# A change to a kernel

A Trainium2 kernel in Tile for eight cores. Each change is traced through the code before it is run; then its result is given, and at the end why.

## The inputs

From the reference program:

~~~python
kernel_name = 'mk_macaron_d1_jaxref_r8_cd50b3'
~~~

The reference program's inputs, by name, type and shape, before any split over the cores:

~~~text
L0_attn_x: bfloat16 [8, 512, 128]
L0_attn_time_mix_k: bfloat16 [1, 1, 128]
L0_attn_time_mix_v: bfloat16 [1, 1, 128]
L0_attn_time_mix_r: bfloat16 [1, 1, 128]
L0_attn_time_decay: bfloat16 [128]
L0_attn_time_first: bfloat16 [128]
L0_attn_Wk: bfloat16 [128, 128]
L0_attn_Wv: bfloat16 [128, 128]
L0_attn_Wr: bfloat16 [128, 128]
L0_attn_Wo: bfloat16 [128, 128]
L0_ffn_gate_w: bfloat16 [128, 8]
L0_ffn_w1: bfloat16 [8, 128, 512]
L0_ffn_w3: bfloat16 [8, 128, 512]
L0_ffn_w2: bfloat16 [8, 512, 128]
~~~

## The kernel

This version passes the check below. Parts that the changes do not touch are left out, as marked.

~~~python
import math
from contextlib import ExitStack
from concourse import mybir
F32 = mybir.dt.float32
F16 = mybir.dt.float16
BF16 = mybir.dt.bfloat16
ALU = mybir.AluOpType
ACT = mybir.ActivationFunctionType
P = 128
E = 8
H = 256
S = 512
SWITCH = 1283
RING = 6
LIMIT = 128.0
CUTS = ((0, 4), (4, 7), (7, 8))
COPIED = ()
GAP = 100
MARGIN = 0
DELTA = ()
STAGE = {"R1": [-3619, -1612], "E1": [5151, -2050], "A": [6162, 308], "R2": [6000, 8552], "E2": [3856, -1517], "W": [1689]}
def input_shard_spec():
    return {"L0_attn_x": (("core_a", "core_b", "hbm"), None, None)}
class Bank:
    def __init__(self, plan, tag, shape, dtype):
        self.plan, self.tag, self.shape, self.dtype = plan, tag, shape, dtype
        self.users = 0
        self.left = 0
        self.turn = plan.made.get(tag, 0)
        plan.made[tag] = self.turn + 1
        self.slot = None
        self.tile = None
    def __call__(self):
        if self.tile is None:
            self.tile = self.plan.pools[self.tag].tile(self.shape, self.dtype, name=self.tag)
        return self.tile
class Op:
    def __init__(self, options, deps, banks, tset, idx):
        self.options, self.deps, self.banks, self.tset, self.idx = options, deps, banks, tset, idx
        self.succ = []
        self.prio = 0
        self.end = None
        self.eng = None
class Plan:
    def __init__(self, slots):
        self.slots = slots
        self.pools = {}
        self.made = {}
        self.bias = 0
        self.ops = []
        self.writer = {}
        self.readers = {}
    def bank(self, tag, shape, dtype=F32):
        return Bank(self, tag, shape, dtype)
    def op(self, options, reads=(), writes=(), banks=(), tset=None, bias=0):
        deps = set()
        keys_r = [("bank", id(k)) if isinstance(k, Bank) else k for k in reads]
        keys_w = [("bank", id(k)) if isinstance(k, Bank) else k for k in writes]
        bk = {k for k in list(reads) + list(writes) if isinstance(k, Bank)}
        o = Op(options, None, bk, tset, len(self.ops))
        o.bias = bias + self.bias
        for k in keys_r:
            deps.update(self.writer.get(k, []))
        for k in keys_w:
            deps.update(self.readers.get(k, []))
            if not (isinstance(k, tuple) and k[0] == "+"):
                deps.update(self.writer.get(k, []))
        for k in keys_r:
            self.readers.setdefault(k, []).append(o)
        for k in keys_w:
            if isinstance(k, tuple) and k[0] == "bank" and self.writer.get(k) and not self.readers.get(k) and "PE" in options:
                self.writer[k] = self.writer[k] + [o]
            else:
                self.writer[k] = [o]
            self.readers[k] = []
        deps.discard(o)
        o.deps = deps
        for d in deps:
            d.succ.append(o)
        for b in bk:
            b.users += 1
        self.ops.append(o)
        return o
    LAT = {"SP": 100, "PE": 200, "ACT": 165, "DVE": 145, "POOL": 150, "DMA": 0}
    def latency(self, a, b):
        if a == b == "PE":
            return 0
        return self.LAT[a]
    def schedule(self):
# ... lines 90 to 104 left out
        while ready:
# ... lines 106 to 141 left out
            hold = [q for q in cands if q[0] <= tmin + GAP and q[2] == now[2] and q[1].prio > now[1].prio + MARGIN]
            s, o, e, c, f = max(hold, key=lambda q: (q[1].prio, -q[1].idx)) if hold else now
            o.eng = e
            o.end = s + c
            o.start = s
            free[e] = o.end
            if e == "ACT" and o.tset and tset not in o.tset:
                tset = o.tset[0]
                f = lambda f=f, t=tset: (self.preload(t), f())
            for b in o.banks:
                if b.slot is None:
                    i = min((x, i) for i, x in enumerate(slot_free[b.tag]) if x is not None)[1]
                    b.slot = i
                    if b.tag in turns:
                        turns[b.tag] += 1
                    slot_free[b.tag][i] = None
                b.left -= 1
                b.used[e] = o.end
                b.last = max(getattr(b, "last", 0), o.end + 200)
                if b.left == 0:
                    slot_free[b.tag][b.slot] = b.last
            order.append((o.start, len(order), o, f))
            ready.remove(o)
            for n in o.succ:
                todo[n] -= 1
                if todo[n] == 0:
                    ready.append(n)
        assert len(order) == len(self.ops)
        return order
    def emit(self):
        for o, d in zip(self.ops, DELTA):
            o.bias = d
        order = self.schedule()
        second = min(o.start for o in self.writer["r10xp0"])
        FILL = ((500, 9000), (second - 9000, second + 500))
        self.total = max(o.end for _, _, o, _ in order)
        last = 0
        fill = None
        for _, _, o, f in order:
            if o.eng == "PE":
                span = [w for w in FILL if w[0] <= o.start <= w[1]]
                n = int((o.start - max(last, span[0][0]) - 50) / 110) if span else 0
                if n > 0:
                    if fill is not span[0]:
                        fill = span[0]
                        spare = self.pools["y"].tile([P, 512], F32, name="y")
                    self.warm(spare, n)
                last = o.end
            f()
def kernel(tc, ins, outs):
    nc = tc.nc
    out = outs[0]
    plan = Plan({"g": 6, "y": 1, "c": 1})
    op = plan.op
    def preload(t):
        if t == "lnexp":
            nc.scalar.preload_act_table_set("natural_log_exp_and_others")
        else:
            nc.scalar.preload_act_table(ACT.Silu)
    plan.preload = preload
    with ExitStack() as ctx:
# ... lines 203 to 207 left out
        def sb(name, shape, dtype=F32):
            return const.tile(shape, dtype, name=name)
        def tmp(name, shape, dtype=F32):
            return scratch.tile(shape, dtype, name=name)
        def dve(cols, rate=1.0, ptr=0):
            return 66 + cols / 0.96 / rate + 60 * ptr
        def act(cols, psum=True, ptr=0):
            return (50 if psum else 93) + cols * 0.833 + 93 * ptr
        def pool(cols):
            return 250 + cols * 1.67
        def pe(*cols):
            return sum(max(25, c / 1.95 + 2.5) for c in cols)
        def copy_opts(n, o, i, psum=True, rate=1.0, engines=("ACT", "DVE")):
            d = {}
            if "ACT" in engines:
                d["ACT"] = (act(n, psum), lambda: nc.scalar.copy(out=o(), in_=i()))
            if "DVE" in engines:
                d["DVE"] = (dve(n, rate), lambda: nc.vector.tensor_copy(out=o(), in_=i()))
            return d
        def tt(n, o, i0, i1, alu, engines=("DVE", "POOL"), rate=1.0):
            d = {}
            if "DVE" in engines:
                d["DVE"] = (dve(n, rate), lambda: nc.vector.tensor_tensor(out=o(), in0=i0(), in1=i1(), op=alu))
            if "POOL" in engines:
                d["POOL"] = (pool(n), lambda: nc.gpsimd.tensor_tensor(out=o(), in0=i0(), in1=i1(), op=alu))
            return d
        def load(t, key, f):
            op({"DMA": (0, f)}, writes=[key])
            plan.ops[-1].options = {"DMA": (0, f)}
            plan.ops[-1].arrive = t
# ... lines 238 to 247 left out
        nc.sync.dma_start(out=xb[:, 1], in_=xv[:, 1])
        small = [(vecs[:, 3 + i:4 + i], ins["L0_attn_" + n][:].rearrange("(p o) -> p o", o=1)) for i, n in enumerate(("time_decay", "time_first"))]
        small += [(vecs[:, i:i + 1], ins["L0_attn_" + n][0, 0, :].rearrange("(p o) -> p o", o=1)) for i, n in enumerate(("time_mix_k", "time_mix_v", "time_mix_r"))]
        small += [(wqs[:, i, :], ins["L0_attn_" + n][:, :]) for i, n in enumerate(("Wk", "Wv", "Wr", "Wo"))]
        small = iter(small)
        for lo, hi in ((0, 1), (1, 2), (2, 4), (4, 6), (6, 8)):
            for to, src in ((w1[:, lo:hi, :], ins["L0_ffn_w1"][lo:hi].rearrange("e d f -> d e f")),
                            (w3[:, lo:hi, :], ins["L0_ffn_w3"][lo:hi].rearrange("e d f -> d e f")),
                            (w2[:, lo:hi, :, :], ins["L0_ffn_w2"][lo:hi].rearrange("e (p j) d -> p e j d", j=4))):
                nc.sync.dma_start(out=to, in_=src)
                if lo > 1:
                    nxt = next(small)
                    nc.sync.dma_start(out=nxt[0], in_=nxt[1])
        def arrives(key, t):
            op({"DMA": (t, lambda: None)}, reads=["dma"], writes=[key, "dma"])
        arrives("x0", 2300)
        arrives("gw", 350)
        arrives("x1", 350)
        for keys, t in ((("a0",), 600), (("b0",), 400), (("c0",), 400), (("a1",), 400), (("b1",), 400), (("c1",), 400)):
            arrives(keys[0], t)
        for e in (2, 4, 6):
            for k in "abc":
                arrives("%s%d" % (k, e), 830 if e == 2 or (e == 4 and k in "ab") else 930)
                arrives("%s%d" % (k, e + 1), 0)
            if e == 4:
                arrives("vecs", 0)
        arrives("wq", 200)
        op({"SP": (11500, lambda: None)})
        onb = sb("onb", [P, P], BF16)
        idb = sb("idb", [P, P], BF16)
        ones = sb("ones", [P, P], F16)
        nhalf = sb("nhalf", [P, 2])
        upper = sb("upper", [P, P], F16)
        iu = sb("iu", [P, P], F16)
        up = tmp("up", [P, P, E], F16)
        down = tmp("down", [P, P, E], F16)
        idh = sb("idh", [P, P], F16)
        idf = sb("idf", [P, P])
        idn = sb("idn", [P, P], F16)
        natural = sb("natural", [P, 1])
        dum = sb("dum", [P, 1])
        xT2 = sb("xT2", [P, S + 1], F16)
        pp = sb("pp", [P, S + 1])
# ... lines 291 to 293 left out
        def constants():
            nc.vector.memset(nhalf[:], -0.5)
            nc.gpsimd.memset(onb[:], 1.0)
            nc.vector.memset(ones[:], 1.0)
            nc.scalar.activation(out=dum[:], in_=nhalf[:, 0:1], func=ACT.Silu)
            nc.gpsimd.affine_select(out=idb[:], in_=onb[:], compare_op=ALU.is_equal, fill=0.0, base=0, pattern=[[-1, P]], channel_multiplier=1)
            nc.gpsimd.iota(iu[:], pattern=[[1, P]], base=1, channel_multiplier=0, allow_small_or_imprecise_dtypes=True)
            nc.gpsimd.affine_select(out=upper[:], in_=ones[:], compare_op=ALU.is_ge, fill=0.0, base=0, pattern=[[1, P]], channel_multiplier=-1)
            nc.vector.tensor_copy(out=up[:, 0:64, :], in_=iu[:, 0:64].unsqueeze(2).to_broadcast([P, 64, E]))
            nc.gpsimd.affine_select(out=idh[:], in_=ones[:], compare_op=ALU.is_equal, fill=0.0, base=0, pattern=[[-1, P]], channel_multiplier=1)
            nc.gpsimd.tensor_copy(out=idf[:], in_=idh[:])
            nc.gpsimd.iota(idn[:], pattern=[[-1, P]], base=P, channel_multiplier=0, allow_small_or_imprecise_dtypes=True)
            nc.vector.memset(natural[:], math.e)
# ... lines 307 to 312 left out
        def warm(t, count):
            for _ in range(count):
                nc.tensor.matmul(t[:, 0:P], lhsT=ones[:], rhs=ones[:], start=True, stop=True)
        plan.warm = warm
        gc = sb("gc", [P, E])
        ghl = sb("ghl", [P, 2, E], F16)
        gps = plan.bank("g", [P, 512])
        op({"PE": (25, lambda: nc.tensor.matmul(gps()[:, 0:E], lhsT=ones[:], rhs=gw[:], start=True, stop=True))}, ["gw"], [gps])
        op({"DVE": (77, lambda: nc.vector.scalar_tensor_tensor(out=gc[:], in0=gps()[:, 0:E], scalar=-1.0 / P, in1=gw[:], op0=ALU.mult, op1=ALU.add))}, [gps], ["gc"])
        op({"DVE": (73, lambda: nc.vector.tensor_copy(out=ghl[:, 0, :], in_=gc[:]))}, ["gc"], ["ghi"])
        op({"DVE": (77, lambda: nc.vector.tensor_tensor(out=ghl[:, 1, :], in0=gc[:], in1=ghl[:, 0, :], op=ALU.subtract))}, ["gc", "ghi"], ["ghl"])
        vf = sb("vf", [P, 5])
        vm = sb("vm", [P, 3])
# ... lines 326 to 328 left out
        def attn_weights():
            op({"DVE": (71, lambda: nc.vector.tensor_copy(out=vf[:], in_=vecs[:]))}, ["vecs"], ["vf"])
            op({"DVE": (71, lambda: nc.vector.tensor_scalar(out=vm[:], in0=vf[:, 0:3], scalar1=-1.0, scalar2=1.0, op0=ALU.mult, op1=ALU.add))}, ["vf"], ["vm"])
            op({"POOL": (505, lambda: nc.gpsimd.tensor_tensor(out=wdec[:, 0:1], in0=natural[:], in1=vf[:, 3:4], op=ALU.pow))}, ["vf"], ["wd0"])
            op({"DVE": (70, lambda: nc.vector.tensor_scalar(out=wdec[:, 1:2], in0=wdec[:, 0:1], scalar1=-1.0, scalar2=None, op0=ALU.mult))}, ["wd0"], ["wdec"])
            op({"DVE": (70, lambda: nc.vector.tensor_tensor(out=wdec[:, 2:3], in0=wdec[:, 1:2], in1=vf[:, 4:5], op=ALU.add))}, ["wdec", "vf"], ["wu"])
            wps = plan.bank("g", [P, 4, P], BF16)
            def tr():
                for i in range(4):
                    nc.tensor.transpose(wps()[:, i, :], wqs[:, i, :], idb[:])
            op({"PE": (pe(P, P, P, P), tr)}, ["wq"], [wps])
            for i in range(3):
                for k, sv in ((0, vf), (1, vm)):
                    def mk(i=i, k=k, sv=sv):
                        return {
                            "DVE": (195, lambda: nc.vector.tensor_scalar(out=wmix[:, i, k, :], in0=wps()[:, i, :], scalar1=sv[:, i:i + 1], scalar2=None, op0=ALU.mult)),
                            "ACT": (act(P, True, 1), lambda: nc.scalar.activation(out=wmix[:, i, k, :], in_=wps()[:, i, :], func=ACT.Copy, scale=sv[:, i:i + 1])),
                        }
                    op(mk(), [wps, "vf", "vm"], ["wmix%d%d" % (i, k)])
            op(copy_opts(P, lambda: woT[:], lambda: wps()[:, 3, :]), [wps], ["woT"])
            op({"POOL": (550, lambda: nc.gpsimd.tensor_copy(out=up[:, 64:P, :], in_=iu[:, 64:P].unsqueeze(2).to_broadcast([P, P - 64, E])))}, ["consts"], ["up2"], bias=-20000)
            op({"POOL": (980, lambda: nc.gpsimd.tensor_copy(out=down[:], in_=idn[:].unsqueeze(2).to_broadcast([P, P, E])))}, ["consts"], ["down"], bias=-20000)
        def layernorm(xin, keys, n, split):
            xn = tmp(n + "xn", [P, 2, P], F16)
            st = sb(n + "st", [P, 2, 6])
            mv = sb(n + "mv", [P, 2, 2])
            ve = sb(n + "ve", [P, 2])
            rstd = sb(n + "rstd", [P, 2])
            for j in range(2):
                op({"DVE": (202, lambda j=j: nc.vector.bn_stats(out=st[:, j, :], in_=xin[:, j, :]))}, [keys[j]], [n + "st%d" % j])
                op({"DVE": (75, lambda j=j: nc.vector.bn_aggr(out=mv[:, j, :], in_=st[:, j, :]))}, [n + "st%d" % j], [n + "mv%d" % j])
            op({"DVE": (70, lambda: nc.vector.tensor_scalar(out=ve[:], in0=mv[:, :, 1], scalar1=1e-5, scalar2=None, op0=ALU.add))}, [n + "mv0", n + "mv1"], [n + "ve"])
            op({"POOL": (664, lambda: nc.gpsimd.tensor_tensor(out=rstd[:], in0=ve[:], in1=nhalf[:], op=ALU.pow))}, [n + "ve"], [n + "rstd"])
            def scaled(j):
                return {"DVE": (240, lambda: nc.vector.tensor_scalar(out=xn[:, j, :], in0=xin[:, j, :], scalar1=mv[:, j, 0:1], scalar2=rstd[:, j:j + 1], op0=ALU.subtract, op1=ALU.mult))}
            op(scaled(0), [keys[0], n + "rstd", n + "mv0"], [n + "xn0"])
            if split:
                nm = sb(n + "nm", [P, 1])
                op({"DVE": (70, lambda: nc.vector.scalar_tensor_tensor(out=nm[:], in0=mv[:, 1, 0:1], scalar=-1.0, in1=rstd[:, 1:2], op0=ALU.mult, op1=ALU.mult))}, [n + "mv1", n + "rstd"], [n + "nm"])
                op({"ACT": (386, lambda: nc.scalar.activation(out=xn[:, 1, :], in_=xin[:, 1, :], func=ACT.Identity, scale=rstd[:, 1:2], bias=nm[:, 0:1]))}, [keys[1], n + "rstd", n + "nm"], [n + "xn1"])
            else:
                op(scaled(1), [keys[1], n + "rstd", n + "mv1"], [n + "xn1"])
            return xn, rstd
        counts = sb("counts", [P, 4, 2, E])
        def transposes(src, keys, ident, dt, n, oap, passes=1):
            tp = plan.bank("g", [P, 2, P], dt)
            def tr():
                for j in range(2):
                    nc.tensor.transpose(tp()[:, j, :], src[:, j, :], ident[:])
            op({"PE": (passes * pe(P, P), tr)}, keys + ["consts"], [tp])
            op(copy_opts(H, oap, lambda: tp()[:], engines=("ACT", "DVE") if passes > 1 else ("ACT",)), [tp], [n])
        def route(h, second, xin, keys):
            n = "r%d%d" % (second, h)
            g = 2 * second + h
            xT = tmp(n + "xT", [P, 2, P], F32 if second else BF16)
            xn, rstd = layernorm(xin, keys, n, second)
            if second:
                transposes(xin, list(keys), idf, F32, n + "xT", lambda: xT[:], 4)
            else:
                transposes(xin, list(keys), idb, BF16, n + "xT", lambda: xT[:])
            lp = plan.bank("g", [P, 512])
            def logits():
                for j in range(2):
                    o = lp()[:, j * E:(j + 1) * E]
                    if second:
                        nc.tensor.matmul(o, lhsT=xT[:, j, :], rhs=gc[:], start=True, stop=True)
                    else:
                        nc.tensor.matmul(o, lhsT=xT[:, j, :], rhs=ghl[:, 0, :], start=True, stop=False)
                        nc.tensor.matmul(o, lhsT=xT[:, j, :], rhs=ghl[:, 1, :], start=False, stop=True)
            op({"PE": (220 if second else 110, logits)}, [n + "xT", "ghl"], [lp])
            def lg():
                return lp()[:, 0:2 * E].rearrange("p (j e) -> p j e", j=2)
            mx = sb(n + "mx", [P, 2, 8])
            M = sb(n + "M", [P, 2, E], F16)
            M2 = M[:].rearrange("p j e -> p (j e)")
            rk = sb(n + "rk", [P, 2, E], F16)
            def maxes():
                for j in range(2):
                    nc.vector.max(out=mx[:, j, :], in_=lg()[:, j, :])
            op({"DVE": (146, maxes)}, [lp], [n + "mx"])
            op({"DVE": (85, lambda: nc.vector.tensor_tensor(out=M[:], in0=lg(), in1=mx[:, :, 1:2].to_broadcast([P, 2, E]), op=ALU.is_ge))}, [lp, n + "mx"], [n + "M"])
            hs = sb(n + "hs", [P, 2, 1])
            z = sb(n + "z", [P, 2, E])
            op({"DVE": (71, lambda: nc.vector.tensor_tensor(out=hs[:], in0=mx[:, :, 0:1], in1=mx[:, :, 1:2], op=ALU.add))}, [n + "mx"], [n + "hs"])
            op({"DVE": (85, lambda: nc.vector.scalar_tensor_tensor(out=z[:], in0=hs[:].to_broadcast([P, 2, E]), scalar=-0.5, in1=lg(), op0=ALU.mult, op1=ALU.add))}, [lp, n + "hs"], [n + "z"])
            rp = plan.bank("g", [P, 512])
            def ranks():
                nc.tensor.matmul(rp()[:, 0:16], lhsT=upper[:], rhs=M2, start=True, stop=True)
                nc.tensor.matmul(rp()[:, 16:32], lhsT=ones[:], rhs=M2, start=True, stop=True)
            op({"PE": (50, ranks)}, [n + "M"], [rp])
            op({"DVE": (85, lambda: nc.vector.tensor_tensor(out=rk[:].rearrange("p j e -> p (j e)"), in0=rp()[:, 0:16], in1=M2, op=ALU.mult))}, [rp], [n + "rk"])
            op({"ACT": (64, lambda: nc.scalar.copy(out=counts[:, g], in_=rp()[:, 16:32].rearrange("p (j e) -> p j e", j=2)))}, [rp], [n + "cnt"])
            W = 128 if second else 64
            Pm = tmp(n + "Pm", [P, 2, W, E], F16)
            Wm = tmp(n + "Wm", [P, 2, E, P], F16) if second else tmp(n + "Wm", [P, E, 2, 64], F16)
            win = [slice(0, 96), slice(32, 128)] if second else [slice(0, 64), slice(0, 64)]
            N = 96 if second else 64
            for j in range(2):
                io = down if (second and j) else up
                op(tt(N * E, lambda j=j: Pm[:, j, win[j], :], lambda io=io, j=j: io[:, win[j], :], lambda j=j: rk[:, j:j + 1, :].to_broadcast([P, N, E]), ALU.is_equal, ("DVE",), 2.0), [n + "rk", "consts"] + (["up2", "down"] if second else []), [n + "Pm%d" % j])
            if second:
                def clear():
                    for j in range(2):
                        nc.gpsimd.memset(Wm[:, j, :, slice(96, 128) if j == 0 else slice(0, 32)], 0.0)
                op({"POOL": (490, clear)}, ["down", "up2"], ["wz" + n], bias=-20000)
            zr = sb(n + "zr", [P, 2, E])
# ... lines 435 to 443 left out
                    def disp(xp=xp, k=k):
                        part = xp()[:, 32:64, :] if k == 0 else xp()[:, 0:32, :]
                        prt = slice(32, 64) if k == 0 else slice(64, 96)
                        nc.tensor.matmul(xp()[:], lhsT=xn[:, k, :], rhs=Pm[:, k, 64 * k:64 * k + 64, :], start=True, stop=False)
                        nc.tensor.matmul(part, lhsT=xn[:, 1 - k, :], rhs=Pm[:, 1 - k, prt, :], start=False, stop=True)
                    op({"PE": (pe(512, 256), disp)}, [n + "xn0", n + "xn1", n + "Pm0", n + "Pm1"], [xp])
                else:
                    op({"PE": (pe(512), lambda xp=xp, k=k: nc.tensor.matmul(xp()[:], lhsT=xn[:, k, :], rhs=Pm[:, k], start=True, stop=True))}, [n + "xn%d" % k, n + "Pm%d" % k], [xp])
                op(copy_opts(512, lambda k=k: xpT[:, :, 64 * k:64 * k + 64], lambda xp=xp: xp()[:].rearrange("p c e -> p e c")), [xp], [n + "xp%d" % k])
            for j in range(2):
                for q in range(2):
                    def weigh(j=j, es=slice(4 * q, 4 * q + 4)):
                        o = Wm[:, j, es, win[j]] if second else Wm[:, es, j, :]
                        nc.gpsimd.tensor_tensor(out=o, in0=Pm[:, j, win[j], es].rearrange("p c e -> p e c"), in1=wt[:, j, es].unsqueeze(2).to_broadcast([P, 4, N]), op=ALU.mult)
# ... lines 458 to 466 left out
        class Experts:
            def __init__(self, h, second, n, xpT, Wm, xin, inkeys, store, outkeys):
                self.h, self.second, self.n, self.xpT, self.Wm, self.xin, self.store = h, second, n, xpT, Wm, xin, store
                self.inkeys, self.outkeys = inkeys, outkeys
                self.tag = "c" if h else "y"
                self.ys = tmp(n + "ys", [P, E, P], F16)
                self.pt = tmp(n + "pt", [P, 1 + second, E, P], F16)
            def weights(self, j):
                src = self.Wm[:, j].rearrange("p e c -> p (e c)") if self.second else self.Wm[:].rearrange("p e j c -> p (e j c)")
                rd = [self.n + "Wm%d%d" % (i, q) for i in ([j] if self.second else [0, 1]) for q in range(2)]
                op({"SP": (2700, lambda: nc.sync.dma_start_transpose(out=self.pt[:, j], in_=src))}, rd, [self.n + "pt%d" % j])
            def expert(self, e):
# ... lines 479 to 488 left out
                s, hh = ring[ks], ring[kh]
                def mm(t, w):
                    for f in range(4):
                        nc.tensor.matmul(t()[:, f, :], lhsT=w[:, e, f::4], rhs=self.xpT[:, e, :], start=True, stop=True)
                def my():
                    for f in range(4):
                        nc.tensor.matmul(y()[:, e - lo, :], lhsT=hh[:, f, :], rhs=w2[:, e, f, :], start=(f == 0), stop=(f == 3))
                rd = [n + "xp0", n + "xp1"]
                op({"PE": (pe(P, P, P, P), lambda: mm(a, w1))}, rd + ["a%d" % e], [a, "hold" + kh])
                op({"PE": (pe(P, P, P, P), lambda: mm(b, w3))}, rd + ["b%d" % e], [b])
                op({"ACT": (478, lambda: nc.scalar.activation(out=s[:], in_=a()[:], func=ACT.Silu))}, [a], [ks], tset=("silu",))
                if e in COPIED:
                    bs = ring["b%d" % self.h]
                    op(copy_opts(512, lambda: bs[:], lambda: b()[:], engines=("ACT",)), [b], ["b%d" % self.h])
                    op(tt(512, lambda: hh[:], lambda: s[:], lambda: bs[:], ALU.mult, ("POOL",)), ["b%d" % self.h, ks], [kh])
                else:
                    op({"DVE": (602, lambda: nc.vector.tensor_tensor(out=hh[:], in0=s[:], in1=b()[:], op=ALU.mult))}, [b, ks], [kh])
                op({"PE": (pe(P, P, P, P), my)}, [kh, "hold" + kh, "c%d" % e], [y])
                if e == hi - 1:
                    op(copy_opts(P * (hi - lo), lambda: self.ys[:, lo:hi, :], lambda: y()[:, 0:hi - lo, :]), [y], [n + "ys%d" % grp])
            def combine(self):
                n = self.n
                if self.second:
                    acc = plan.bank("c", [P, 2, P])
                    for g, (lo, hi) in enumerate(CUTS):
                        def mm(lo=lo, hi=hi):
                            for j in range(2):
                                for e in range(lo, hi):
                                    nc.tensor.matmul(acc()[:, j, :], lhsT=self.pt[:, j, e, :], rhs=self.ys[:, e, :], start=(e == 0 and j == 0), stop=(e == E - 1), skip_group_check=True)
                        op({"PE": (pe(*[P] * (2 * (hi - lo))), mm)}, [n + "pt0", n + "pt1", n + "ys%d" % g] + ([n + "acc%d" % (g - 1)] if g else []), [acc, n + "acc%d" % g])
                    op({"DVE": (335, lambda: nc.vector.tensor_tensor(out=self.store, in0=self.xin, in1=acc()[:], op=ALU.add))}, [acc] + self.inkeys, self.outkeys)
                else:
                    for j in range(2):
                        acc = plan.bank("y" if j else "c", [P, 512])
                        cuts = ((0, 8, 0),) if j else [(lo, hi, g) for g, (lo, hi) in enumerate(CUTS)]
                        for g, (lo, hi, q) in enumerate(cuts):
                            def mm(lo=lo, hi=hi, j=j, acc=acc):
                                for e in range(lo, hi):
                                    r = slice(64 * j, 64 * j + 64)
                                    nc.tensor.matmul(acc()[:, 0:P], lhsT=self.pt[r, 0, e, :], rhs=self.ys[r, e, :], start=(e == 0), stop=(e == E - 1))
                            ysk = [n + "ys%d" % i for i in range(len(CUTS))] if j else [n + "ys%d" % q]
                            op({"PE": (pe(*[P] * (hi - lo)), mm)}, [n + "pt0"] + ysk + ([n + "acc%d" % (g - 1)] if g else []), [acc] + ([] if j else [n + "acc%d" % g]))
                        op({"DVE": (202, lambda acc=acc, j=j: nc.vector.tensor_tensor(out=self.store[:, j, :], in0=self.xin[:, j, :], in1=acc()[:, 0:P], op=ALU.add))}, [acc, self.inkeys[j]], [self.outkeys[j]])
        def attention(h, xin, inkeys, outkeys):
            n = "at%d" % h
            o = H * h
            cur = slice(o + 1, o + H + 1)
            prv = slice(o, o + H)
            last = ["at%d" % (h - 1)] if h else []
            xn, _ = layernorm(xin, inkeys, n, True)
            transposes(xn, [n + "xn0", n + "xn1"], idh, F16, n + "xT", lambda: xT2[:, cur].rearrange("p (t j) -> p j t", j=2))
            kb = plan.bank("g", [P, 512])
            vr = plan.bank("g", [P, 2, H])
            def proj(i):
                t = vr()[:, i - 1, :] if i else kb()[:, 0:H]
                nc.tensor.matmul(t, lhsT=wmix[:, i, 0, :], rhs=xT2[:, cur], start=True, stop=False)
                nc.tensor.matmul(t, lhsT=wmix[:, i, 1, :], rhs=xT2[:, prv], start=False, stop=True)
            xk = [n + "xT"] + [q + "xT" for q in last]
            op({"PE": (2 * pe(H), lambda: proj(0))}, xk + ["wmix00", "wmix01"], [kb])
            op({"PE": (4 * pe(H), lambda: (proj(1), proj(2)))}, xk + ["wmix10", "wmix11", "wmix20", "wmix21"], [vr])
            v = tmp(n + "v", [P, H], F16)
            w = wdec[:, 1:2]
            lk = lambda s: [q + s for q in last]
            op({"DVE": (643, lambda: nc.vector.tensor_tensor_scan(out=pp[:, cur], data0=w.to_broadcast([P, H]), data1=kb()[:, 0:H], initial=pp[:, o:o + 1], op0=ALU.add, op1=ALU.max))}, [kb, "wdec"] + lk("pp"), [n + "pp"])
            ex = tmp(n + "ex", [P, 5, H])
            e0 = tmp(n + "e0", [P, H])
            ee = tmp(n + "ee", [P, 3, H], F16)
            sg = tmp(n + "sg", [P, H])
            df = tmp(n + "df", [P, H])
            op({"DVE": (396, lambda: nc.vector.scalar_tensor_tensor(out=df[:], in0=pp[:, prv], scalar=vf[:, 4:5], in1=kb()[:, 0:H], op0=ALU.subtract, op1=ALU.subtract))}, [kb, "vf", n + "pp"] + lk("pp"), [n + "df"])
            op({"ACT": (357, lambda: nc.scalar.activation(out=ex[:, 4, :], in_=vr()[:, 1, :], func=ACT.Relu, bias=thirty[:, 0:1])),
                "DVE": (333, lambda: nc.vector.tensor_scalar(out=ex[:, 4, :], in0=vr()[:, 1, :], scalar1=30.0, scalar2=0.0, op0=ALU.add, op1=ALU.max))}, [vr], [n + "ex4"])
            op(copy_opts(H, lambda: v[:], lambda: vr()[:, 0, :]), [vr], [n + "v"])
            def clip(i, add, alu):
                def f(eng):
                    if add:
                        return eng.tensor_scalar(out=ex[:, i, :], in0=df[:], scalar1=wdec[:, 2:3], scalar2=0.0, op0=ALU.add, op1=alu)
                    return eng.tensor_scalar(out=ex[:, i, :], in0=df[:], scalar1=0.0, scalar2=None, op0=alu)
                d = {"DVE": (260 if add else 200, lambda: f(nc.vector))}
                if not add:
                    d["POOL"] = (600, lambda: f(nc.gpsimd))
                if alu == ALU.max:
                    if add:
                        d["ACT"] = (400, lambda: nc.scalar.activation(out=ex[:, i, :], in_=df[:], func=ACT.Relu, bias=wdec[:, 2:3]))
                    else:
                        d["ACT"] = (307, lambda: nc.scalar.activation(out=ex[:, i, :], in_=df[:], func=ACT.Relu))
                op(d, [n + "df"] + (["wu"] if add else []), [n + "ex%d" % i])
            clip(0, True, ALU.min)
            clip(1, True, ALU.max)
            clip(2, False, ALU.min)
            clip(3, False, ALU.max)
            op({"ACT": (95, lambda: nc.scalar.activation(out=dum[:], in_=vf[:, 4:5], func=ACT.Exp, scale=0.0))}, [n + "v", "vf"], [n + "dum"], tset=("lnexp",))
            dst = [e0[:], ee[:, 0, :], ee[:, 1, :], ee[:, 2, :]]
            for i in range(4):
                op({"ACT": (307, lambda i=i: nc.scalar.activation(out=dst[i], in_=ex[:, i, :], func=ACT.Exp, scale=1.0 if i in (0, 2) else -1.0))}, [n + "ex%d" % i], [n + "ee%d" % i], tset=("lnexp",))
            op({"ACT": (400, lambda: nc.scalar.activation(out=sg[:], in_=ex[:, 4, :], func=ACT.Exp, scale=-1.0, bias=thirty[:, 0:1]))}, [n + "ex4"], [n + "sg"], tset=("lnexp",))
            e2v = tmp(n + "e2v", [P, 2, H], F16)
            den = tmp(n + "den", [P, 2, H], F16)
# ... lines 587 to 589 left out
            def tt2(*a):
                return tt(H, *a, rate=2.0)
            op({"DVE": (643, lambda: nc.vector.tensor_tensor_scan(out=bb[:, cur], data0=e0[:], data1=ee[:, 0, :], initial=bb[:, o:o + 1], op0=ALU.mult, op1=ALU.add))}, [n + "ee0", n + "ee1"] + lk("bb"), [n + "bb"])
            op(tt2(lambda: e2v[:, 0, :], lambda: ee[:, 0, :], lambda: v[:], ALU.mult), [n + "ee1", n + "v"], [n + "e2v"])
            op(tt2(lambda: e2v[:, 1, :], lambda: ee[:, 2, :], lambda: v[:], ALU.mult), [n + "ee3", n + "v"], [n + "e3v"])
            op(tt2(lambda: den[:, 0, :], lambda: ee[:, 1, :], lambda: bb[:, prv], ALU.mult), [n + "ee2", n + "bb"] + lk("bb"), [n + "d0"])
            op({"DVE": (643, lambda: nc.vector.tensor_tensor_scan(out=aa[:, cur], data0=e0[:], data1=e2v[:, 0, :], initial=aa[:, o:o + 1], op0=ALU.mult, op1=ALU.add))}, [n + "ee0", n + "e2v"] + lk("aa"), [n + "aa"])
            op(tt2(lambda: den[:, 1, :], lambda: den[:, 0, :], lambda: ee[:, 2, :], ALU.add), [n + "ee3", n + "d0"], [n + "d1"])
            op({"DVE": (333, lambda: nc.vector.scalar_tensor_tensor(out=dn2[:, 0, :], in0=sg[:], scalar=1.0, in1=den[:, 1, :], op0=ALU.add, op1=ALU.mult))}, [n + "d1", n + "sg"], [n + "ds"])
            op(tt2(lambda: num[:, 0, :], lambda: ee[:, 1, :], lambda: aa[:, prv], ALU.mult), [n + "ee2", n + "aa"] + lk("aa"), [n + "n0"])
            op({"ACT": (307, lambda: nc.scalar.activation(out=dn2[:, 1, :], in_=dn2[:, 0, :], func=ACT.Ln))}, [n + "ds"], [n + "ld"], tset=("lnexp",))
            op({"ACT": (307, lambda: nc.scalar.activation(out=inv[:], in_=dn2[:, 1, :], func=ACT.Exp, scale=-1.0))}, [n + "ld"], [n + "d2"], tset=("lnexp",))
            op(tt2(lambda: num[:, 1, :], lambda: num[:, 0, :], lambda: e2v[:, 1, :], ALU.add), [n + "n0", n + "e3v"], [n + "n1"])
            rw = tmp(n + "rw", [P, H], F16)
            op(tt2(lambda: rw[:], lambda: num[:, 1, :], lambda: inv[:], ALU.mult), [n + "n1", n + "d2"], [n + "rw"])
            ao = plan.bank("g", [P, 512])
            def proj_out():
                for j in range(2):
                    nc.tensor.matmul(ao()[:, P * j:P * j + P], lhsT=rw[:, j::2], rhs=woT[:], start=True, stop=True)
            op({"PE": (pe(P, P), proj_out)}, [n + "rw", "woT"], [ao])
            x2 = sb(n + "x2", [P, 2, P])
            for j in range(2):
                op({"DVE": (202, lambda j=j: nc.vector.tensor_tensor(out=x2[:, j, :], in0=xin[:, j, :], in1=ao()[:, P * j:P * j + P], op=ALU.add))}, [ao, inkeys[j]], [outkeys[j]])
            return x2
        x1 = sb("x1t", [P, 2, 2, P])
        sent = [sb("sent0", [P, H + 16], BF16), sb("sent1", [P, H], BF16)]
        mine = [t[:, 0:H].rearrange("p (j d) -> p j d", j=2) for t in sent]
        nc.vector.memset(sent[0][:, H:H + 16], 0.0)
        kx = [["x0", "x0"], ["x1", "x1"]]
        k1 = [["p10", "p11"], ["p12", "p13"]]
        k2 = [["q10", "q11"], ["q12", "q13"]]
        k3 = [["o10", "o11"], ["o12", "o13"]]
        E1, E2, x2 = [], [], []
        for h in range(2):
            plan.bias = STAGE["R1"][h]
            E1.append(Experts(h, 0, *route(h, 0, xb[:, h], kx[h]), xb[:, h], kx[h], x1[:, h], k1[h]))
        plan.bias = STAGE["W"][0]
        attn_weights()
        for h in range(2):
            plan.bias = STAGE["E1"][h]
            E1[h].weights(0)
            for e in range(E):
                E1[h].expert(e)
            E1[h].combine()
        for h in range(2):
            plan.bias = STAGE["A"][h]
            x2.append(attention(h, x1[:, h], k1[h], k2[h]))
            plan.bias = STAGE["R2"][h]
            E2.append(Experts(h, 1, *route(h, 1, x2[h], k2[h]), x2[h], k2[h], mine[h], k3[h]))
        for h in range(2):
            plan.bias = STAGE["E2"][h]
            E2[h].weights(0)
            E2[h].weights(1)
            for e in range(E):
                E2[h].expert(e)
            E2[h].combine()
        chk = sb("chk", [P, 80])
        cmx = sb("cmx", [P, 1])
        plan.bias = -4000
        op({"POOL": (220, lambda: nc.gpsimd.tensor_scalar(out=chk[:, 0:32].rearrange("p (g j e) -> p g j e", g=2, j=2), in0=counts[:, 0:2], scalar1=2.0, scalar2=None, op0=ALU.mult))}, ["r00cnt", "r01cnt"], ["chk0"])
        op({"POOL": (220, lambda: nc.gpsimd.tensor_tensor(out=chk[:, 32:48].rearrange("p (g e) -> p g e", g=2), in0=counts[:, 2:4, 0, :], in1=counts[:, 2:4, 1, :], op=ALU.add))}, ["r10cnt", "r11cnt"], ["chk1"])
        op({"POOL": (220, lambda: nc.gpsimd.tensor_scalar(out=chk[:, 48:80].rearrange("p (g j e) -> p g j e", g=2, j=2), in0=counts[:, 2:4], scalar1=32.0, scalar2=None, op0=ALU.add))}, ["r10cnt", "r11cnt"], ["chk2"])
        op({"DVE": (150, lambda: nc.vector.tensor_reduce(out=cmx[:], in_=chk[:], op=ALU.max, axis=mybir.AxisListType.X))}, ["chk0", "chk1", "chk2"], ["cmx"])
        op({"DVE": (70, lambda: nc.vector.tensor_scalar(out=sent[0][:, H:H + 1], in0=cmx[:], scalar1=LIMIT, scalar2=None, op0=ALU.is_gt))}, ["cmx"], ["flag"])
        plan.bias = 0
        with tc.manual_schedule():
            constants()
# ... lines 657 to 659 left out
        ov = out[:, :, :].rearrange("r (h p j) d -> p h r (j d)", h=2, p=P)
        def store(h, src):
            for i, eng in enumerate((nc.sync, nc.scalar)):
                eng.dma_start(out=ov[:, h, 4 * i:4 * i + 4], in_=src[:, 4 * i:4 * i + 4, 0:H])
        fmax = sb("fmax", [1, 1])
        fint = sb("fint", [1, 1], mybir.dt.int32)
        with tc.collective(replica_groups=[list(range(8))], shared_outs=[e[:] for e in every], sems=2) as cc:
            for h in range(2):
                cc.remote_dma_broadcast_einops(every[h][:], sent[h][:], remote_sem=cc.sems[h], repeat="R p f -> S p R f")
# ... lines 669 to 676 left out
        with tc.If(over > 0):
            def bank(shape, dtype=F32, tag="g"):
                return plan.pools[tag].tile(shape, dtype, name=tag)
            def norm(xin, xn):
                st = work.tile([P, 4, 6], F32, name="dst")
                mv = work.tile([P, 4, 2], F32, name="dmv")
# ... lines 683 to 685 left out
                ve = work.tile([P, 4], F32, name="dve_")
                nc.vector.tensor_scalar(out=ve[:], in0=mv[:, :, 1], scalar1=1e-5, scalar2=None, op0=ALU.add)
                rstd = work.tile([P, 4], F32, name="drstd")
# ... lines 689 to 691 left out
                return rstd
            def flip(src, dst, ident, dt, timed=False):
                tp = bank([P, 4, P], dt)
                for c in range(4):
                    nc.tensor.transpose(tp[:, c, :], src[:, c, :], ident[:])
                if timed:
                    nc.scalar.copy(out=dst.rearrange("p (h t j) -> p h j t", h=2, j=2), in_=tp[:].rearrange("p (h j) t -> p h j t", h=2))
                else:
                    nc.scalar.copy(out=dst, in_=tp[:].rearrange("p c t -> p (c t)"))
            def dense(x, xn, xT, second):
                if second:
                    xg = xT
                else:
                    xg = work.tile([P, S], BF16, name="dxg")
# ... lines 706 to 709 left out
                lg = work.tile([P, 4, E], F32, name="dlg")
# ... lines 711 to 719 left out
                mx = work.tile([P, 4, 8], F32, name="dmx")
                for c in range(4):
                    nc.vector.max(out=mx[:, c, :], in_=lg[:, c, :])
                hs = work.tile([P, 4, 1], F32, name="dhs")
                nc.vector.tensor_tensor(out=hs[:], in0=mx[:, :, 0:1], in1=mx[:, :, 1:2], op=ALU.add)
                wi = work.tile([P, 4, E], F32, name="dwi")
# ... lines 726 to 730 left out
                top = work.tile([P, 4, E], F32, name="dtop")
                nc.vector.tensor_tensor(out=top[:], in0=lg[:], in1=mx[:, :, 1:2].to_broadcast([P, 4, E]), op=ALU.is_ge)
                nc.vector.tensor_tensor(out=wi[:], in0=wi[:], in1=top[:], op=ALU.mult)
                for e in range(E):
                    hh = work.tile([P, 4, S], F16, name="dh")
                    for f in range(4):
# ... lines 737 to 740 left out
                        s = work.tile([P, S], F16, name="ds")
# ... lines 742 to 749 left out
            x = work.tile([P, 4, P], F32, name="dx")
            xn = work.tile([P, 4, P], F16, name="dxn")
            xT = work.tile([P, S], F16, name="dxT")
# ... lines 753 to 760 left out
            big = work.tile([P, 7, S], F32, name="dbig")
# ... lines 762 to 781 left out
            rw = work.tile([P, S], F16, name="drw")
# ... lines 783 to 789 left out
            last = work.tile([P, 2, H], BF16, name="dlast")
            nc.vector.tensor_copy(out=last[:].rearrange("p h (j d) -> p (h j) d", j=2), in_=x[:])
            got = [work.tile([P, 8, H], BF16, name="dgot%d" % h) for h in range(2)]
# ... lines 793 to 798 left out
~~~

## The check

Each version is built for the chip and then run in the instruction-level simulator with its race detector on. The run must end, and the outputs must be finite and agree with the reference within bounds. A version can fail by a data race, a semaphore race, a deadlock, NaN or inf, wrong values, a read of memory that it has not written, or a refusal by the build. The simulator fills memory that was never written with NaN and refuses most reads of bytes that still belong to an earlier tile. Tile gives a tile its slot at its first write; tiles of one tag take their slots in the order in which the code first writes them, while other ready work may be reordered; a deadlock over slots is found when the kernel is built.

## Change 1, to the kernel above

~~~diff
--- before.py
+++ after.py
@@ -173,7 +173,8 @@
             o.bias = d
         order = self.schedule()
         second = min(o.start for o in self.writer["r10xp0"])
-        FILL = ((500, 9000), (second - 9000, second + 500))
+        idle = max(o.end for k in ("p12",) for o in self.writer[k])
+        FILL = ((500, 9000), (idle + 300, second + 500))
         self.total = max(o.end for _, _, o, _ in order)
         last = 0
         fill = None
@@ -272,7 +273,7 @@
             if e == 4:
                 arrives("vecs", 0)
         arrives("wq", 200)
-        op({"SP": (11500, lambda: None)})
+        op({"SP": (11800, lambda: None)})
         onb = sb("onb", [P, P], BF16)
         idb = sb("idb", [P, P], BF16)
         ones = sb("ones", [P, P], F16)
@@ -348,24 +349,29 @@
             op(copy_opts(P, lambda: woT[:], lambda: wps()[:, 3, :]), [wps], ["woT"])
             op({"POOL": (550, lambda: nc.gpsimd.tensor_copy(out=up[:, 64:P, :], in_=iu[:, 64:P].unsqueeze(2).to_broadcast([P, P - 64, E])))}, ["consts"], ["up2"], bias=-20000)
             op({"POOL": (980, lambda: nc.gpsimd.tensor_copy(out=down[:], in_=idn[:].unsqueeze(2).to_broadcast([P, P, E])))}, ["consts"], ["down"], bias=-20000)
-        def layernorm(xin, keys, n, split):
+        def layernorm(xin, keys, n, split, bank=None):
+            if bank is not None:
+                src = lambda j: bank()[:, j, :]
+                keys = [bank, bank]
+            else:
+                src = lambda j: xin[:, j, :]
             xn = tmp(n + "xn", [P, 2, P], F16)
             st = sb(n + "st", [P, 2, 6])
             mv = sb(n + "mv", [P, 2, 2])
             ve = sb(n + "ve", [P, 2])
             rstd = sb(n + "rstd", [P, 2])
             for j in range(2):
-                op({"DVE": (202, lambda j=j: nc.vector.bn_stats(out=st[:, j, :], in_=xin[:, j, :]))}, [keys[j]], [n + "st%d" % j])
+                op({"DVE": (202, lambda j=j: nc.vector.bn_stats(out=st[:, j, :], in_=src(j)))}, [keys[j]], [n + "st%d" % j])
                 op({"DVE": (75, lambda j=j: nc.vector.bn_aggr(out=mv[:, j, :], in_=st[:, j, :]))}, [n + "st%d" % j], [n + "mv%d" % j])
             op({"DVE": (70, lambda: nc.vector.tensor_scalar(out=ve[:], in0=mv[:, :, 1], scalar1=1e-5, scalar2=None, op0=ALU.add))}, [n + "mv0", n + "mv1"], [n + "ve"])
             op({"POOL": (664, lambda: nc.gpsimd.tensor_tensor(out=rstd[:], in0=ve[:], in1=nhalf[:], op=ALU.pow))}, [n + "ve"], [n + "rstd"])
             def scaled(j):
-                return {"DVE": (240, lambda: nc.vector.tensor_scalar(out=xn[:, j, :], in0=xin[:, j, :], scalar1=mv[:, j, 0:1], scalar2=rstd[:, j:j + 1], op0=ALU.subtract, op1=ALU.mult))}
+                return {"DVE": (240, lambda: nc.vector.tensor_scalar(out=xn[:, j, :], in0=src(j), scalar1=mv[:, j, 0:1], scalar2=rstd[:, j:j + 1], op0=ALU.subtract, op1=ALU.mult))}
             op(scaled(0), [keys[0], n + "rstd", n + "mv0"], [n + "xn0"])
             if split:
                 nm = sb(n + "nm", [P, 1])
                 op({"DVE": (70, lambda: nc.vector.scalar_tensor_tensor(out=nm[:], in0=mv[:, 1, 0:1], scalar=-1.0, in1=rstd[:, 1:2], op0=ALU.mult, op1=ALU.mult))}, [n + "mv1", n + "rstd"], [n + "nm"])
-                op({"ACT": (386, lambda: nc.scalar.activation(out=xn[:, 1, :], in_=xin[:, 1, :], func=ACT.Identity, scale=rstd[:, 1:2], bias=nm[:, 0:1]))}, [keys[1], n + "rstd", n + "nm"], [n + "xn1"])
+                op({"ACT": (386, lambda: nc.scalar.activation(out=xn[:, 1, :], in_=src(1), func=ACT.Identity, scale=rstd[:, 1:2], bias=nm[:, 0:1]))}, [keys[1], n + "rstd", n + "nm"], [n + "xn1"])
             else:
                 op(scaled(1), [keys[1], n + "rstd", n + "mv1"], [n + "xn1"])
             return xn, rstd
@@ -383,7 +389,7 @@
             xT = tmp(n + "xT", [P, 2, P], F32 if second else BF16)
             xn, rstd = layernorm(xin, keys, n, second)
             if second:
-                transposes(xin, list(keys), idf, F32, n + "xT", lambda: xT[:], 4)
+                transposes(xin, list(keys), idf, F32, n + "xT", lambda: xT[:], 2)
             else:
                 transposes(xin, list(keys), idb, BF16, n + "xT", lambda: xT[:])
             lp = plan.bank("g", [P, 512])
@@ -395,7 +401,7 @@
                     else:
                         nc.tensor.matmul(o, lhsT=xT[:, j, :], rhs=ghl[:, 0, :], start=True, stop=False)
                         nc.tensor.matmul(o, lhsT=xT[:, j, :], rhs=ghl[:, 1, :], start=False, stop=True)
-            op({"PE": (220 if second else 110, logits)}, [n + "xT", "ghl"], [lp])
+            op({"PE": (500 if second else 110, logits)}, [n + "xT", "ghl"], [lp])
             def lg():
                 return lp()[:, 0:2 * E].rearrange("p (j e) -> p j e", j=2)
             mx = sb(n + "mx", [P, 2, 8])
@@ -518,24 +524,26 @@
                         op({"PE": (pe(*[P] * (2 * (hi - lo))), mm)}, [n + "pt0", n + "pt1", n + "ys%d" % g] + ([n + "acc%d" % (g - 1)] if g else []), [acc, n + "acc%d" % g])
                     op({"DVE": (335, lambda: nc.vector.tensor_tensor(out=self.store, in0=self.xin, in1=acc()[:], op=ALU.add))}, [acc] + self.inkeys, self.outkeys)
                 else:
-                    for j in range(2):
-                        acc = plan.bank("y" if j else "c", [P, 512])
-                        cuts = ((0, 8, 0),) if j else [(lo, hi, g) for g, (lo, hi) in enumerate(CUTS)]
-                        for g, (lo, hi, q) in enumerate(cuts):
-                            def mm(lo=lo, hi=hi, j=j, acc=acc):
+                    acc = self.acc = plan.bank("c", [P, 2, P])
+                    def residual():
+                        for j in range(2):
+                            nc.tensor.matmul(acc()[:, j, :], lhsT=idb[:], rhs=self.xin[:, j, :], start=(j == 0), stop=False, skip_group_check=True)
+                    op({"PE": (pe(P, P), residual)}, [self.inkeys[0], "consts"], [acc, n + "acc-1"])
+                    for g, (lo, hi) in enumerate(CUTS):
+                        def mm(lo=lo, hi=hi):
+                            for j in range(2):
+                                r = slice(64 * j, 64 * j + 64)
                                 for e in range(lo, hi):
-                                    r = slice(64 * j, 64 * j + 64)
-                                    nc.tensor.matmul(acc()[:, 0:P], lhsT=self.pt[r, 0, e, :], rhs=self.ys[r, e, :], start=(e == 0), stop=(e == E - 1))
-                            ysk = [n + "ys%d" % i for i in range(len(CUTS))] if j else [n + "ys%d" % q]
-                            op({"PE": (pe(*[P] * (hi - lo)), mm)}, [n + "pt0"] + ysk + ([n + "acc%d" % (g - 1)] if g else []), [acc] + ([] if j else [n + "acc%d" % g]))
-                        op({"DVE": (202, lambda acc=acc, j=j: nc.vector.tensor_tensor(out=self.store[:, j, :], in0=self.xin[:, j, :], in1=acc()[:, 0:P], op=ALU.add))}, [acc, self.inkeys[j]], [self.outkeys[j]])
-        def attention(h, xin, inkeys, outkeys):
+                                    nc.tensor.matmul(acc()[:, j, :], lhsT=self.pt[r, 0, e, :], rhs=self.ys[r, e, :], start=False, stop=(e == E - 1), skip_group_check=True)
+                        op({"PE": (pe(*[P] * (2 * (hi - lo))), mm)}, [n + "pt0", n + "ys%d" % g, n + "acc%d" % (g - 1)], [acc, n + "acc%d" % g])
+                    op(copy_opts(H, lambda: self.store, lambda: acc()[:]), [acc], [self.outkeys[0]])
+        def attention(h, xin, inkeys, outkeys, bank):
             n = "at%d" % h
             o = H * h
             cur = slice(o + 1, o + H + 1)
             prv = slice(o, o + H)
             last = ["at%d" % (h - 1)] if h else []
-            xn, _ = layernorm(xin, inkeys, n, True)
+            xn, _ = layernorm(None, None, n, True, bank)
             transposes(xn, [n + "xn0", n + "xn1"], idh, F16, n + "xT", lambda: xT2[:, cur].rearrange("p (t j) -> p j t", j=2))
             kb = plan.bank("g", [P, 512])
             vr = plan.bank("g", [P, 2, H])
@@ -608,16 +616,15 @@
                     nc.tensor.matmul(ao()[:, P * j:P * j + P], lhsT=rw[:, j::2], rhs=woT[:], start=True, stop=True)
             op({"PE": (pe(P, P), proj_out)}, [n + "rw", "woT"], [ao])
             x2 = sb(n + "x2", [P, 2, P])
-            for j in range(2):
-                op({"DVE": (202, lambda j=j: nc.vector.tensor_tensor(out=x2[:, j, :], in0=xin[:, j, :], in1=ao()[:, P * j:P * j + P], op=ALU.add))}, [ao, inkeys[j]], [outkeys[j]])
+            op({"DVE": (335, lambda: nc.vector.tensor_tensor(out=x2[:].rearrange("p j d -> p (j d)"), in0=xin.rearrange("p j d -> p (j d)"), in1=ao()[:, 0:H], op=ALU.add))}, [ao, inkeys[0]], [outkeys[0]])
             return x2
         x1 = sb("x1t", [P, 2, 2, P])
         sent = [sb("sent0", [P, H + 16], BF16), sb("sent1", [P, H], BF16)]
         mine = [t[:, 0:H].rearrange("p (j d) -> p j d", j=2) for t in sent]
         nc.vector.memset(sent[0][:, H:H + 16], 0.0)
         kx = [["x0", "x0"], ["x1", "x1"]]
-        k1 = [["p10", "p11"], ["p12", "p13"]]
-        k2 = [["q10", "q11"], ["q12", "q13"]]
+        k1 = [["p10", "p10"], ["p12", "p12"]]
+        k2 = [["q10", "q10"], ["q12", "q12"]]
         k3 = [["o10", "o11"], ["o12", "o13"]]
         E1, E2, x2 = [], [], []
         for h in range(2):
@@ -633,7 +640,7 @@
             E1[h].combine()
         for h in range(2):
             plan.bias = STAGE["A"][h]
-            x2.append(attention(h, x1[:, h], k1[h], k2[h]))
+            x2.append(attention(h, x1[:, h], k1[h], k2[h], E1[h].acc))
             plan.bias = STAGE["R2"][h]
             E2.append(Experts(h, 1, *route(h, 1, x2[h], k2[h]), x2[h], k2[h], mine[h], k3[h]))
         for h in range(2):
~~~

### Trace

1. The hunks in order.
 - `emit`: the second fill window now starts at `idle + 300`, from writers of key `p12`; it governs warm-up matmuls on a `y` tile.
 - The placeholder on `SP` goes from 11500 to 11800; a cost only.
 - `layernorm`: optional `bank`; the reads of x may come from PSUM.
 - `route`: cost factors 4→2 and 220→500.
 - `combine` of the first experts: the two accumulators (`c` for j=0, `y` for j=1) become one `c` bank of [P, 2, P]; identity matmuls add x; one copy writes `x1`.
 - `attention`: takes that bank for its layernorm; the two final adds become one; the signature gains `bank`.
 - Keys `k1`, `k2` collapse to one name per half; the caller passes `E1[h].acc`.

2. The fill window. Is `p12` a real key with an end? `op(copy_opts(H, ...), [acc], [self.outkeys[0]])` with h=1 writes `p12`, and `schedule()` sets `o.end` before the new line reads it. Could the spare `y` tile meet a live `y` bank? The y groups of both halves of the first experts use `y`; the j=1 accumulator has left it. The next user is `E2[0]`, whose first `my` needs xp copies, eight matmuls, a Silu of 478 and a product of 602, so it falls later than `second + 500`. With bias 5151 against -2050 for E1, the first half is favoured to finish before `p12`. No cycle is visible here, though the exact times depend on the partly omitted `schedule`.

3. The costs: 11800, `2` and 500 enter only the option tuples. The plan order may move, but the dependencies come from the keys and from Tile. `passes > 1` remains true at 2, so the copy of the float32 transpose keeps both engine options. Closed.

4. `layernorm(None, None, n, True, bank)`. Does anything still touch `xin` or `keys` as None? The branch sets `src` to `bank()[:, j, :]` and `keys = [bank, bank]`; bn_stats, `scaled(0)` and the split activation all use `src`. With split true, `scaled(1)` is not called. The readers are VectorE and ScalarE, both allowed on PSUM, each with one PSUM tensor; the GpSimd pow reads `ve` and `nhalf`, both SBUF. The bank is complete before these reads: they read the Bank, so `plan.op` adds as dependencies all its PE writers, which accumulate in `self.writer[k] + [o]`. Emission order then gives Tile the read-after-write edge. Each of the five readers counts in `b.users`, so the slot is held until the last one. Closed.

5. Slots of `c`, one buffer. Bank creation order on `c` is acc of half 0, then acc of half 1; the y groups of half 1 use `y`. Could the early residual of half 1 take the only slot before acc of half 0? It needs only `x1` and `consts`, so it is ready early. `Bank.turn` and `turns[b.tag] += 1` record an order, but the test that uses it lies in omitted lines of `schedule`. The printed counters suggest the order acc0, acc1. acc0 is released by the copy and by attention 0's layernorm, none of which needs half 1's experts, so no printed cycle exists.

6. The residual. `nc.tensor.matmul(acc()[:, j, :], lhsT=idb[:], rhs=self.xin[:, j, :], start=(j == 0), stop=False, ...)`. `idb` is BF16, and the first route transposes the same xin into a BF16 tile with `idb`, so the dtypes agree. Output is [P, 2, 128] float32, 1024 bytes, in one bank. j=0 with start clears the bits of the whole bank over all four quadrants and writes columns 0..127. j=1 without start finds columns 128..255 clear and overwrites. The Trainium skill's PSUM page gives exactly this rule. Later matmuls carry `start=False` and add. Are the accumulations ordered after the residual? Key `acc-1` is written by the residual and read by group 0. The values are right as plain arithmetic.

7. The group matmuls. Run group 0, `(lo, hi) = (0, 4)`:
 - j=0: `r = slice(0, 64)`; e=0..3: `lhsT=self.pt[0:64, 0, e, :]`, `rhs=self.ys[0:64, e, :]`, output `acc()[:, 0, :]`. Row tile at 0, height 64.
 - j=1: `r = slice(64, 128)`; e=0..3: operands start at partition 64, output `acc()[:, 1, :]`. Row tile at 64.
 Group 1 (4..6) and group 2 (7) repeat the alternation: row 0, then row 64. After group 0's last row-64 matmul, group 1 begins again at row 0 in the same bank.
 Question: may a row-0 matmul and the row-64 matmul behind it be in flight together, writing the same bank? Outputs span all 128 partitions for both, so every quadrant is shared. Different columns do not separate them: a bank is one RAM per partition.

8. What orders them? The boundary e=3, j=0 then e=0, j=1 sits inside one `mm()` on one TensorE queue, and no other engine intervenes. Tile's page gives two TensorE instructions queue order only, and excepts writes from different row tiles into one bank, where each row tile is to have its own PSUM tile. The Trainium skill's PSUM page says different row tiles cannot access the same PSUM bank at the same time and that software must synchronise them; two such writes raise the collision, or give silently wrong sums at 1–2 columns. The matmuls here are 128 columns wide. The Trainium skill's TensorE page explains the overlap: row-tiled matmuls run concurrently, starting about 4 ns apart. In-order completion does not stop writes from coinciding.

9. Did the removed block avoid this? Its `plan.bank("y" if j else "c", [P, 512])` gave row 0 bank `c` and row 64 bank `y`. The new `plan.bank("c", [P, 2, P])` drops that separation. The second-layer `combine` also puts j=0 and j=1 in one bank, but uses `self.pt[:, j, e, :]`, all 128 rows, a single row tile. So the conflict is specific to the new first-layer block.

10. Remaining places. `copy_opts(H, ...)` moves float32 PSUM to `x1[:, h]`, matching shapes; one key covers both j halves. The add over `xin.rearrange("p j d -> p (j d)")` has 256 contiguous columns and one PSUM input. `k2` names both halves `q10`, and that one add writes both. Nothing unsafe here.

11. Weighing. The arithmetic, keys and slots hold on the printed lines. The row-0/row-64 writes into the single `c` bank happen on every schedule, back to back within `mm`, with nothing but queue order between them. The expected first failure is a PSUM bank conflict reported as a race; the remaining doubts are the omitted turn test in `schedule` and whether the detector covers the row-tile case.

Verdict before the run: it fails with a data race (chance of passing: 12 in 100).

### Result

The version failed with a data race.

~~~text
concourse.bass_interp.WorkerRaceCondition: Worker process crashed during simulation: 1 (exit code 1), 2 (exit code 1), 3 (exit code 1), 4 (exit code 1), 5 (exit code 1), 6 (exit code 1), 7 (exit code 1), 8 (exit code 1)
Worker 1 raised bass_rust.PsumBankConflict: PSUM bank conflict (core 0): PE WRITE(c_351) and the earlier PE WRITE(c_351) both use PSUM bank 7, partitions 0-31, and nothing orders them: the earlier instruction is PE instruction #418 and engine PE is only synchronized with PE instructions through #378. PSUM collision: two Tensor Engine matmuls from different row tiles (stationary operands at SBUF partitions 0 and 64, tiling mode 64x128) write the same PSUM bank quadrant (partitions 0-127 and 0-127) without ordering. The PE array runs different row tiles of one tiling mode concurrently; on trn2 t [cut]
Prior Instruction I-682 :  PE Matmult out=[dt.float32@c_351_set:[[256, 128], [1, 128]]] in=[dt.float16@r00ys_214_set+384:[[1024, 64], [1, 128]], dt.float16@r00pt_215_set+384:[[1024, 64], [1, 128]]] start_tensor_calc=False stop_tensor_calc=False tile_size=(64, 128) tile_position=(0, 0) ldweights=False  layer=timed_kernel
Current Instruction I-683 :  PE Matmult out=[dt.float32@c_351_set+128:[[256, 128], [1, 128]]] in=[dt.float16@r00ys_214_set+65536:[[1024, 64], [1, 128]], dt.float16@r00pt_215_set+65536:[[1024, 64], [1, 128]]] start_tensor_calc=False stop_tensor_calc=False tile_size=(64, 128) tile_position=(64, 0) ldweights=False  layer=timed_kernel
Prior Instruction Traceback:
File "kernel.py", line 664, in kernel
plan.emit()
File "kernel.py", line 191, in emit
f()
File "kernel.py", line 537, in mm
nc.tensor.matmul(acc()[:, j, :], lhsT=self.pt[r, 0, e, :], rhs=self.ys[r, e, :], start=False, stop=(e == E - 1), skip_group_check=True)
Current Ins
~~~

## Trying a fix

Steps 7 to 9 found this fault: I-682 has `tile_position=(0, 0)`, I-683 `(64, 0)`, both writing `c_351` in PSUM bank 7, the second at +128. Queue order alone joins them. Each row tile needs its own bank, residual included.

~~~diff
--- before.py
+++ after.py
@@ -352,6 +352,6 @@
         def layernorm(xin, keys, n, split, bank=None):
             if bank is not None:
-                src = lambda j: bank()[:, j, :]
-                keys = [bank, bank]
+                src = lambda j: bank[j]()[:, 0:P]
+                keys = list(bank)
             else:
                 src = lambda j: xin[:, j, :]
@@ -525,17 +525,16 @@
                     op({"DVE": (335, lambda: nc.vector.tensor_tensor(out=self.store, in0=self.xin, in1=acc()[:], op=ALU.add))}, [acc] + self.inkeys, self.outkeys)
                 else:
-                    acc = self.acc = plan.bank("c", [P, 2, P])
-                    def residual():
-                        for j in range(2):
-                            nc.tensor.matmul(acc()[:, j, :], lhsT=idb[:], rhs=self.xin[:, j, :], start=(j == 0), stop=False, skip_group_check=True)
-                    op({"PE": (pe(P, P), residual)}, [self.inkeys[0], "consts"], [acc, n + "acc-1"])
-                    for g, (lo, hi) in enumerate(CUTS):
-                        def mm(lo=lo, hi=hi):
-                            for j in range(2):
+                    self.acc = [plan.bank("g" if j else "c", [P, 512]) for j in range(2)]
+                    for j, acc in enumerate(self.acc):
+                        def residual(j=j, acc=acc):
+                            nc.tensor.matmul(acc()[:, 0:P], lhsT=idb[:], rhs=self.xin[:, j, :], start=True, stop=False)
+                        op({"PE": (pe(P), residual)}, [self.inkeys[j], "consts"] + ([n + "ys%d" % (len(CUTS) - 1)] if j else []), [acc])
+                        for g, (lo, hi) in enumerate(CUTS):
+                            def mm(lo=lo, hi=hi, j=j, acc=acc):
                                 r = slice(64 * j, 64 * j + 64)
                                 for e in range(lo, hi):
-                                    nc.tensor.matmul(acc()[:, j, :], lhsT=self.pt[r, 0, e, :], rhs=self.ys[r, e, :], start=False, stop=(e == E - 1), skip_group_check=True)
-                        op({"PE": (pe(*[P] * (2 * (hi - lo))), mm)}, [n + "pt0", n + "ys%d" % g, n + "acc%d" % (g - 1)], [acc, n + "acc%d" % g])
-                    op(copy_opts(H, lambda: self.store, lambda: acc()[:]), [acc], [self.outkeys[0]])
+                                    nc.tensor.matmul(acc()[:, 0:P], lhsT=self.pt[r, 0, e, :], rhs=self.ys[r, e, :], start=False, stop=(e == E - 1))
+                            op({"PE": (pe(*[P] * (hi - lo)), mm)}, [n + "pt0", n + "ys%d" % g], [acc])
+                        op(copy_opts(P, lambda j=j: self.store[:, j, :], lambda acc=acc: acc()[:, 0:P]), [acc], [self.outkeys[j]])
         def attention(h, xin, inkeys, outkeys, bank):
             n = "at%d" % h
~~~

Rows 0 and 64 now write separate live tiles, so they cannot share a bank. Each bank starts with its own residual and closes with expert 7. The second accumulator takes one of six `g` slots, only after the last `ys` copy, and keeps `y` free for the warm-up. Risks are slot pressure on `g` in the left-out scheduler lines, and the detector's view of a full-height residual followed by a row-64 matmul in one bank. Chance of passing: 77 in 100.

The patched version passed the check.

The run confirms that separate banks for the two row tiles clear the conflict, and that a full-height residual followed by row-64 matmuls in one bank passes the check; the patched version was not run on a chip. The patch cures the fault. It gives up the shared accumulator and the single copy into `x1`, and holds a `g` slot per half. The wait of the j=1 residual on `ys2` was not tested alone.

## Why change 1 failed

The deciding rule is in the Trainium skill's PSUM page: two row tiles must not write one bank at the same time, and software must order them. Disjoint columns of the bank do not help. Before the change, `plan.bank("y" if j else "c", [P, 512])` gave each row tile its own bank.

A run of the failing version on a chip would be expected to fail too: the page measured error 1004 for such writes at 4 or more columns per matmul, and here there are 128 (this kernel: not run).

The trace in hindsight. The trace's forecast was right, by the real cause. Steps 7 and 8 decided it: they named the boundary "e=3, j=0 then e=0, j=1" and denied that queue order or different columns protect it. Step 9 found the lost protection.

Steps 2 and 5 rested in part on left-out lines of `schedule`. The first result settles two doubts: the detector does cover row tiles, and the build found no slot deadlock, because the simulation started. The values of step 6 were not run to an output in the failing version; in the patched version, where each bank starts with its own residual, the outputs agree with the reference.

When a change merges accumulators of matmuls of one tiling mode whose stationary operands start at different SBUF partitions, check that each row tile still has its own PSUM bank, or that a wait or an explicit drain orders their writes where they share a bank and quadrant; disjoint columns and TensorE queue order do not separate them.
